# A change to a kernel

A Trainium2 kernel in raw Bass. Each change is traced through the code before it is run; then its result is given, and at the end why.

## The inputs

From the reference program:

~~~python
kernel_name = 'mk_metaformer_d4_conv_nchw256_r4_2789e0'
~~~

The reference program's inputs, by name, type and shape:

~~~text
x: float32 [4, 64, 16, 16]
L0_conv_W: float32 [64, 64]
L0_conv_b: float32 [64]
L0_ffn_Wr: float32 [64, 8]
L0_ffn_br: float32 [8]
L0_ffn_W1: float32 [8, 64, 128]
L0_ffn_b1: float32 [8, 128]
L0_ffn_W2: float32 [8, 128, 64]
L0_ffn_b2: float32 [8, 64]
L0_ffn_gamma: float32 [64]
L0_ffn_beta: float32 [64]
L1_conv_w1: float32 [64, 64, 1, 1]
L1_conv_b1: float32 [64]
L1_conv_w3: float32 [64, 64, 3, 3]
L1_conv_b3: float32 [64]
L1_conv_w5: float32 [64, 64, 5, 5]
L1_conv_b5: float32 [64]
L1_conv_wq: float32 [32, 64, 1, 1]
L1_conv_bq: float32 [32]
L1_conv_wk: float32 [32, 64, 1, 1]
L1_conv_bk: float32 [32]
L1_conv_wv: float32 [64, 64, 1, 1]
L1_conv_bv: float32 [64]
L1_conv_sigma: float32 []
L1_conv_ca_w1: float32 [4, 64, 1, 1]
L1_conv_ca_w2: float32 [64, 4, 1, 1]
L1_conv_sa_w: float32 [1, 2, 7, 7]
L1_conv_tail_w: float32 [64, 128, 1, 1]
L1_conv_tail_b: float32 [64]
L1_ffn_Wg: float32 [64, 8]
L1_ffn_bg: float32 [8]
L1_ffn_W1: float32 [8, 64, 256]
L1_ffn_b1: float32 [8, 256]
L1_ffn_W2: float32 [8, 256, 64]
L1_ffn_b2: float32 [8, 64]
L2_conv_conv_w: float32 [64, 256]
L2_conv_gamma: float32 [64]
L2_conv_beta: float32 [64]
L2_ffn_gate_w: float32 [64, 8]
L2_ffn_gate_b: float32 [8]
L2_ffn_W1: float32 [8, 64, 128]
L2_ffn_b1: float32 [8, 128]
L2_ffn_W2: float32 [8, 128, 64]
L2_ffn_b2: float32 [8, 64]
L3_conv_Wk: float32 [64, 64]
L3_conv_bk: float32 [64]
L3_conv_Wq: float32 [64, 64]
L3_conv_bq: float32 [64]
L3_conv_Wv: float32 [64, 64]
L3_conv_bv: float32 [64]
L3_conv_Wr: float32 [64, 64]
L3_conv_br: float32 [64]
L3_conv_w_dw: float32 [64, 2]
L3_ffn_gate_w: float32 [64, 8]
L3_ffn_gate_b: float32 [8]
L3_ffn_W1: float32 [8, 64, 128]
L3_ffn_b1: float32 [8, 128]
L3_ffn_W2: float32 [8, 128, 64]
L3_ffn_b2: float32 [8, 64]
~~~

## The kernel

This version passes the check below. Parts that the changes do not touch are left out, as marked.

~~~python
import math
import numpy as np
import concourse.bass as bass
from concourse import mybir
from contextlib import ExitStack
BATCH, CH, SIDE = 4, 64, 16
PIX = SIDE * SIDE
HALVES, INNER = 2, BATCH // 2
PART = HALVES * CH
PART_SCALE = 1024.0
COLS = INNER * PIX
TILES = COLS // 128
EXPERTS, TOP_K = 8, 2
HIDDEN = [128, 256, 128, 128]
# ... lines 15 to 17 left out
LN_EPS = [1e-6, 1e-5, 1e-5, 1e-6, 1e-5, 1e-6, 1e-5, 1e-6, 1e-5]
# ... lines 19 to 34 left out
        at, spans[pack] = 0, {}
# ... lines 36 to 40 left out
def metaformer(nc, a):
    F32, F16, BF16 = mybir.dt.float32, mybir.dt.float16, mybir.dt.bfloat16
    ALU, ACT, AX = mybir.AluOpType, mybir.ActivationFunctionType, mybir.AxisListType.X
    mm, tr = nc.tensor.matmul, nc.tensor.transpose
    act = nc.scalar.activation
    V, G = nc.vector, nc.gpsimd
    SPANS, WIDTHS = pack_plan()
    with ExitStack() as ctx:
        def sb(name, shape, dt=F32):
            return ctx.enter_context(nc.sbuf_tensor(name, shape, dt))
        def sem(name):
            return ctx.enter_context(nc.semaphore(name))
        both = [ctx.enter_context(nc.psum_tensor(f"banks{2 * i}{2 * i + 1}", [128, 1024], F32)) for i in range(2)]
        bank = [both[i // 2][:, (i % 2) * 512:(i % 2 + 1) * 512] for i in range(4)]
# ... lines 55 to 57 left out
        stage = [sb(f"w1_stage{l}", [128, EXPERTS * HIDDEN[l]]) for l in range(4)]
        w1_hi = [sb(f"w1_hi{l}", [128, EXPERTS * HIDDEN[l]], F16) for l in range(4)]
# ... lines 60 to 70 left out
        gauss = sb("gauss", [128, 2 * 2 * PIX])
        squares = sb("squares", [PART, COLS])
        rstd = sb("rstd", [PART, COLS])
        normed = 3 * [sb(f"normed{k}", [PART, COLS]) for k in range(3)]
# ... lines 75 to 81 left out
        term = [sb(f"term{i}", [PART, COLS]) for i in range(3)]
        total = sb("total", [PART, COLS])
        def P(p, name):
            o, w = SPANS[p][name]
            return pack[p][:, o:o + w]
        def chunk(t, j):
            return t[:, j * PIX:(j + 1) * PIX]
        def tile(t, i):
            return t[:, i * 128:(i + 1) * 128]
        names = """act_chain ao_ps att_exp att_in att_ps attn bn_ab bn_out bn_ps bn_rstd bn_stats bn_var
# ... lines 92 to 98 stand in the diff
            q_max q_ps q_sb qc_ps qc_sb qk_done qk_lin qk_sb qk_sq route_exp route_logits route_logits0
            route_parts routed route_rows route_shift route_transposed sa_in sa_map sa_ps small_loaded
            split_act split_lo split_pool tail toeplitz_loaded tok_a tok_d tok_ps v3_ps v3_rows
            v_hi v_lo v_rows v_rows_ps vtok vtok_ps w1_loaded0 w1_loaded1 w1_loaded2 w1_loaded3
            w1_split0 w1_split1 w1_split2 w1_split3 w2_loaded0 w2_loaded1 w2_loaded2 w2_loaded3 x_loaded
            x_ready y_ps z_ps z_rows""".split()
        S = {n: sem(n) for n in names}
        block = ctx.enter_context(nc.Block())
        @block.sync
        def _(sp):
            sp.dma_start(x_in[:, :], a["x"]).then_inc(S["x_loaded"], 16)
            sp.dma_start(pack["l0"][:, :], a["pack_l0"]).then_inc(S["l0_loaded"], 16)
            sp.dma_start(stage[0][:, :], a["w1_0"]).then_inc(S["w1_loaded0"], 16)
# ... lines 112 to 115 left out
            sp.dma_start(stage[1][:, :], a["w1_1"]).then_inc(S["w1_loaded1"], 16)
# ... lines 117 to 119 left out
            sp.dma_start(gauss[:, :], a["gauss"]).then_inc(S["gauss_loaded"], 16)
            for l in (2, 3):
                sp.dma_start(stage[l][:, :], a[f"w1_{l}"]).then_inc(S[f"w1_loaded{l}"], 16)
# ... lines 123 to 126 left out
                sp.dma_start(a["out"][:, j * PIX:(j + 1) * PIX], chunk(x[8], j)).then_inc(S["out_stored"], 16)
            sp.wait_ge(S["out_stored"], 32)
        mixer = [sb(f"mixer{i}", [128, COLS]) for i in range(6)]
        qnorm, rnorm, unit, t_rows = mixer[0:4]
        O, QK, gated, cbam, ao_n, nonlocal_ = mixer
        bn_relu = mixer[2]
        ekey, query, qtok = mixer[0], mixer[1], mixer[2:6]
# ... lines 134 to 141 stand in the diff
        sq_sim = sb("sq_sim", [128, BATCH * 512])
        x1_beta = sb("x1_beta", [PART, COLS])
        rt = {n: sb(f"rt_{n}", [128, 64]) for n in "logit shifted exp eq r oh1 rest oh2 mask picked weight rem less inverse".split()}
        rs_ = {n: sb(f"rts_{n}", [128, 8]) for n in "peak at peak2 sum inv".split()}
        parts = sb("parts", [128, TILES * 128], F16)
        rows = sb("rows", [128, COLS], F16)
# ... lines 148 to 166 left out
        fbias = sb("fbias", [128, 8])
        peak = sb("peak", [128, 8])
        Z = sb("Z", [128, 8])
        iZ = sb("iZ", [128, 8])
        spare = [buf[:, i * COLS:(i + 1) * COLS] for buf in hidden for i in range(2)]
        elev, lap = spare[0:3], spare[3:5]
        spare = [buf[:, i * COLS:(i + 1) * COLS] for buf in (relu_sim, sq_sim) for i in range(4)]
        y_sb = spare
        tok = dict(zip("v l1 l2 ek e0 e1 e2 value".split(), spare))
        qs = sb("qs", [128, 24])
        ctx_bd = sb("ctx_bd", [128, 256])
        mix_bd = sb("mix_bd", [128, 256])
        att_exp = sb("att_exp", [128, 6 * 64])
        att_peak, att_bias, att_z, att_inv = (sb(f"att_{n}", [128, 6]) for n in "peak bias z inv".split())
        mix_sum = sb("mix_sum", [128, 128])
# ... lines 182 to 187 stand in the diff
            return ap.rearrange("p (y x) -> p y x", x=SIDE)
        pads = [padded[h][:, :].rearrange("p (b y x) -> p b y x", b=INNER, y=PAD_SIDE) for h in range(2)]
        def spread_to(ap, n):
            g = ap.shape[1]
            return ap.unsqueeze(2).broadcast_to([ap.shape[0], g, n])
        def repeat(ap, n):
            return ap.unsqueeze(1).broadcast_to([ap.shape[0], n, ap.shape[1]])
        def g8(ap):
            return ap.rearrange("p (g e) -> p g e", e=8)
        class Steps:
            def __init__(self, eng, name):
                self.eng, self.sem, self.n = eng, S[name], 0
            def mark(self, ins):
                ins.then_inc(self.sem, 1)
                self.n += 1
                return self.n
            def link(self, ins):
                self.mark(ins)
                self.eng.wait_ge(self.sem, self.n)
# ... lines 207 to 221 left out
        def _(pe):
            def busy(n, out):
                cols = out.shape[-1]
                for _ in range(n):
                    mm(out, idle_work[:, 0:128], idle_work[:, 0:cols], start=True, stop=True)
# ... lines 227 to 238 left out
            def norm(k, src, ready):
                for j in range(INNER):
                    center(k, j, src, ready)
                averages(k)
            def x_ready(k):
                return lambda j: pe.wait_ge(S["x_ready"], x_count(k, j))
            def experts(l, k):
# ... lines 246 to 260 left out
                def up_straight(u, j):
                    e, f = divmod(u, fc)
                    at = e * HIDDEN[l] + f * 128
# ... lines 264 to 271 left out
                def up_split(u):
                    e, f = divmod(u, fc)
                    at = e * HIDDEN[l] + f * 128
# ... lines 275 to 287 left out
                def spread(e):
                    at, r = e // 2 * 128, slice(64 * (e % 2), 64 * (e % 2) + 32)
# ... lines 290 to 358 left out
                busy(5 if l == 1 else 8, bank[2][:, :])
            pe.wait_ge(S["idle_work_zero"], 1)
            busy(11, bank[0][:, :])
            pe.wait_ge(S["first_loaded"], 16)
            norm(0, x[0], lambda j: pe.wait_ge(S["x_loaded"], 16))
            for j in range(INNER):
                pe.wait_ge(S["l0_xn"], j + 1)
                for h in range(HALVES):
                    for m in range(2):
                        at = j * PIX + m * 128
# ... lines 369 to 382 stand in the diff
                        at = (2 * j + m) * 128 + 64 * h
                        last = mm(bank[5 + j][64 * h:64 * h + 64, 0:PIX], t_rows[:, at:at + 64],
# ... lines 385 to 393 stand in the diff
                average(3, j)
            busy(NORM_TAIL[3], bank[0][:, :])
            image = lambda ap: ap.rearrange("p (y x) -> p y x", x=SIDE)
            def queries_keys(j):
                pe.wait_ge(S["l1_loaded"], 16)
                pe.wait_ge(S["conv_out"], j + 1)
                for h in range(HALVES):
                    last = mm(qk_ps[j][64 * h:64 * h + 64, 0:PIX], P("l1", f"qk{h}"), chunk(O, j), start=True, stop=True)
                last.then_inc(S["qk_done"], 1)
            def channel_hidden(j):
                pe.wait_ge(S["ca_in"], j + 1)
                pe.wait_ge(S["ca_top"], j + 1)
                mm(gate_ps[j][0:8, 0:2], P("l1", "ca1"), stats[:, 2 * j:2 * j + 2], start=True, stop=True)\
                    .then_inc(S["ca_h"], 1)
            def channel_gates(j):
                pe.wait_ge(S["small_loaded"], 48)
                pe.wait_ge(S["ca_r"], j + 1)
                mm(gate_ps[j][:, 0:1], ca2[0:8, :], ca_in[:, j:j + 1], start=True, stop=True).then_inc(S["ca_s"], 1)
# ... lines 412 to 419 left out
            def distances(j):
# ... lines 421 to 423 left out
                for h in range(HALVES):
                    for m in range(2):
                        at = j * PIX + m * 128
# ... lines 427 to 432 left out
                    last = tr(tile(gate_ps[j], m), tile(gated, 2 * j + m), P("l0", "identity"))
                last.then_inc(S["c_tok"], 1)
            def spatial_gates(j):
                pe.wait_ge(S["toeplitz_loaded"], 16)
                pe.wait_ge(S["sa_in"], 2 * j + 2)
                for c in range(2):
                    for n in range(2):
                        for h in range(HALVES):
                            at = 8 * j + 4 * c + 2 * n + h
# ... lines 442 to 445 left out
            def attend(j, rows_=range(4)):
                pe.wait_ge(S["v_rows"], j + 1)
                pe.wait_ge(S["attn"], 2 * j + 2)
                for r in rows_:
                    for m in range(2):
                        for h in range(HALVES):
                            i = 2 * j + h
                            at = i * 512 + m * PIX + r
# ... lines 454 to 523 left out
            pe.wait_ge(S["ln_out"], 2 * 5 + 1)
            mm(by_row(y_ps[0]), P("l2", "w0"), in_rows[:, 0], start=True, stop=False)
            pe.wait_ge(S["ln_out"], 2 * 5 + 2)
# ... lines 527 to 532 left out
            for j in range(INNER):
                r = slice(64 * j, 64 * j + 64)
                mm(y_ps[j], z_rows[r, :], P("l2", "up")[r, :], start=False, stop=True).then_inc(S["y_ps"], 1)
            busy(6, bank[3][:, :])
            pe.wait_ge(S["bn_stats"], 1)
            mm(bank[4][:, 0:2], P("l2", "pair_mean"), bn[:, 6:8], start=True, stop=True).then_inc(S["bn_ps"], 1)
            busy(11, bank[3][:, :])
            norm(6, x[5], x_ready(5))
            experts(2, 6)
            norm(7, x[6], x_ready(6))
            U = normed[7]
            pe.wait_ge(S["l3_loaded"], 16)
            pe.wait_ge(S["gauss_loaded"], 16)
            pe.wait_ge(S["ln_out"], 16)
            for i in range(TILES):
                last = tr(tile(bank[3], i), tile(U, i), P("l0", "identity"))
            last.then_inc(S["vtok_ps"], 1)
# ... lines 550 to 558 stand in the diff
            last.then_inc(S["q_ps"], 1)
            def to_tokens(b, src):
# ... lines 561 to 573 stand in the diff
            to_tokens(2, lap[1])
# ... lines 575 to 586 stand in the diff
            for j in range(INNER):
                for v, (en, ln) in enumerate((("e0", "v"), ("e1", "l1"), ("e2", "l2"))):
                    for n in range(2):
                        for h in range(HALVES):
                            at = (2 * j + n) * 128 + 64 * h
                            last = mm(bank[6 + j][64 * h:64 * h + 64, v * 64:(v + 1) * 64], tok[en][:, at:at + 64],
                                      tok[ln][:, at:at + 64], start=n == 0, stop=n == 1)
                last.then_inc(S["att_ps"], 1)
                if j == 0:
                    pe.wait_ge(S["ctx_sb"], 2)
                    for b in range(INNER):
                        last = mm(bank[0][:, b * 64:(b + 1) * 64], ctx_bd[:, b * 128:(b + 1) * 128], wr_scaled[:, :],
# ... lines 599 to 602 left out
                last = tr(tile(bank[1], i), tile(qtok[3], i), P("l0", "identity"))
# ... lines 604 to 613 left out
        def _(sc):
            sc.dma_start(pack["first"][:, :], a["pack_first"]).then_inc(S["first_loaded"], 16)
            nc.scalar.preload_act_table_set(ROOTS)
            st = Steps(sc, "act_chain")
            def square(k, j):
                sc.wait_ge(S["ln_centered"], 2 * k + j + 1)
                act(chunk(squares, j), bank[4 + j][:, 0:PIX], ACT.Square).then_inc(S["ln_squared"], 1)
            def inverse_deviation(k, j):
                sc.wait_ge(S["ln_variance"], 2 * k + j + 1)
                act(chunk(rstd, j), bank[6 + j][:, 0:PIX], ACT.Abs_reciprocal_sqrt,
                    bias=P("first", "eps6" if LN_EPS[k] == 1e-6 else "eps5")).then_inc(S["ln_rstd"], 1)
            def norm(k):
                for j in range(INNER):
                    square(k, j)
                for j in range(INNER):
                    inverse_deviation(k, j)
            def split(k, l):
                sc.wait_ge(S["ln_out"], 2 * k + 1)
                act(chunk(split_x[0], 0)[0:64, :], chunk(normed[k], 0)[0:64, :], ACT.Copy).then_inc(S["split_act"], 1)
                nc.scalar.preload_act_table_set("gelu_and_others")
            def tanh_half(out, in_):
                return act(out, in_, ACT.Tanh, scale=0.5)
            def experts(l, between):
                fc, base = fc_of[l], unit_base[l]
                for u in range(NE * fc):
                    e, f = divmod(u, fc)
                    if u >= 3:
                        sc.wait_ge(S["moe_y"], base + u - 2)
                    sc.wait_ge(S["moe_hidden"], base + u + 1)
                    act(hidden[u % 3][:, :], both[u % 2][:, :], ACT.Gelu,
                        bias=P(f"l{l}", "e_b1")[:, e * fc + f:e * fc + f + 1]).then_inc(S["moe_gelu"], 1)
# ... lines 645 to 647 left out
                    if u and u % fc == 0 and (l == 0 or e < NE - 2):
                        sc.wait_ge(S["moe_y"], base + u)
                        act(y_sb[e], bank[4 + e % 2][:, :], ACT.Identity, bias=P(f"l{l}", "e_b2")[:, e:e + 1])\
                            .then_inc(S["moe_y_sb"], 1)
                    if l == 0 and u:
                        between(u)
                if l:
                    sc.wait_ge(S["moe_wide"], NE * l)
                    act(last_wide[:, :], bank[7][:, :], ACT.Copy).then_inc(S["last_wide"], 1)
                nc.scalar.preload_act_table_set(ROOTS)
            def route_exp(l):
                def step(u):
                    if u == 0:
                        sc.wait_ge(S["route_shift"], l)
                        tanh_half(rt["exp"][:, :], rt["shifted"][:, :]).then_inc(S["route_exp"], 1)
                return step
            sc.wait_ge(S["first_loaded"], 16)
            for j in range(INNER):
                square(0, j)
            for j in range(INNER):
                sc.wait_ge(S["l0_q"], j + 1)
                act(chunk(rnorm, j), chunk(qnorm, j), ACT.Abs_reciprocal_sqrt, scale=float(CH << 10))\
                    .then_inc(S["l0_rn"], 1)
            for j in range(INNER):
                inverse_deviation(0, j)
# ... lines 673 to 686 stand in the diff
            inverse_deviation(3, 0)
            square(3, 1)
            for j in range(INNER):
                if j:
                    inverse_deviation(3, 1)
                sc.wait_ge(S["ln_out"], 2 * 3 + j + 1)
                for h in range(HALVES):
                    act(pads[h][64 * h:64 * h + 64, j, 2:2 + SIDE, 2:2 + SIDE],
                        grid(chunk(normed[3], j)[64 * h:64 * h + 64, :]), ACT.Copy).then_inc(S["v_hi"], 1)
            nc.scalar.preload_act_table_set(EXPS)
            sc.wait_ge(S["pool_setup"], SETUP)
            def similarities(j):
                sc.wait_ge(S["neg_scale"], 1)
                marks = []
                for i in (2 * j, 2 * j + 1):
                    sc.wait_ge(S["dist"], i + 1)
                    cut = slice(i * 512, (i + 1) * 512)
                    marks.append(st.mark(act(simil[:, cut], bank[4 + i][:, :], ACT.Exp, scale=neg_scale[:, 0:1])))
                for i in (2 * j, 2 * j + 1):
                    cut = slice(i * 512, (i + 1) * 512)
                    sc.wait_ge(st.sem, marks[i - 2 * j])
                    act(attn[:, cut], simil[:, cut], ACT.Exp, bias=P("first", "minus_one")).then_inc(S["attn"], 1)
            def gate_pixels(j):
                sc.wait_ge(S["sa_ps"], j + 1)
                tanh_half(chunk(sa, j), gate_ps[j][:, 0:PIX]).then_inc(S["sa_map"], 1)
            for j in range(INNER):
                sc.wait_ge(S["conv_done"], j + 1)
                act(chunk(O, j), conv_ps[j][:, 0:PIX], ACT.Identity, bias=conv_b[:, 0:1],
                    accum_out=stats[:, 2 * j:2 * j + 1]).then_inc(S["conv_out"], 1)
                sc.wait_ge(S["qk_done"], j + 1)
                act(chunk(QK, j), qk_ps[j][:, 0:PIX], ACT.Identity, bias=P("l1", "qk_b")).then_inc(S["qk_sb"], 1)
                sc.wait_ge(S["qk_sb"], j + 1)
                for h in range(HALVES):
# ... lines 720 to 723 left out
                    if h == 0:
                        sc.wait_ge(S["ca_s"], j + 1)
                        tanh_half(ca[:, 2 * j:2 * j + 1], gate_ps[j][:, 0:1]).then_inc(S["ca_e"], 1)
# ... lines 727 to 732 left out
            split(4, 1)
            experts(1, route_exp(1))
            norm(5)
            sc.wait_ge(S["bn_var"], 1)
            act(bn[:, 13:14], bn[:, 11:12], ACT.Abs_reciprocal_sqrt, bias=P("first", "eps5")).then_inc(S["bn_rstd"], 1)
            sc.wait_ge(S["bn_ab"], 2)
            act(chunk(bn_relu, 1), bank[2][:, 0:PIX], ACT.Relu, bias=bn[:, 16:17], scale=bn[:, 14:15])\
                .then_inc(S["bn_out"], 1)
            norm(6)
            split(6, 2)
            experts(2, route_exp(2))
            norm(7)
# ... lines 745 to 764 stand in the diff
            act(qtok[2][:, :], qtok[1][:, :], ACT.Exp).then_inc(S["q_exp"], 1)
            for j in range(INNER):
                sc.wait_ge(S["att_in"], j + 1)
                for v in range(3):
                    c = 3 * j + v
                    act(att_exp[:, c * 64:(c + 1) * 64], bank[6 + j][:, v * 64:(v + 1) * 64], ACT.Exp,
                        scale=iZ[:, 2 + c:3 + c], bias=att_bias[:, c:c + 1], accum_out=att_z[:, c:c + 1])\
                        .then_inc(S["att_exp"], 1)
            sc.wait_ge(S["qc_ps"], 1)
            act(query[:, :], bank[1][:, :], ACT.Copy).then_inc(S["qc_sb"], 1)
            nc.scalar.preload_act_table_set(ROOTS)
            norm(8)
# ... lines 777 to 779 left out
        def _(ve):
            st = Steps(ve, "dve_chain")
            TT, TS, STT = V.tensor_tensor, V.tensor_scalar, V.scalar_tensor_tensor
            def rmax(out, in_):
                return V.tensor_reduce(out, in_, AX, ALU.max)
            def rsum(out, in_):
                return V.tensor_reduce(out, in_, AX, ALU.add)
            def norm_chunk(k, j):
                ve.wait_ge(S["ln_rstd"], 2 * k + j + 1)
                TT(chunk(normed[k], j), bank[4 + j][:, 0:PIX], chunk(rstd, j), ALU.mult).then_inc(S["ln_out"], 1)
            def norm(k):
                for j in range(INNER):
                    norm_chunk(k, j)
            def split_low(k, l, j):
                for h in ((0, 1), (1, 0))[j]:
# ... lines 795 to 799 left out
                    TT(chunk(split_x[h], j)[other, :], chunk(normed[k], j)[here, :], chunk(split_x[h], j)[here, :],
                       ALU.subtract).then_inc(S["split_lo"], 1)
# ... lines 802 to 814 left out
            def route(k, l):
# ... lines 816 to 824 left out
                rank, oh1, oh2, rest = P("l0", "rank"), rt["oh1"][:, :], rt["oh2"][:, :], rt["rest"][:, :]
                first_at_peak(rt["shifted"][:, :], 64, rank, oh1)
                without_first(rt["logit"][:, :], 64)
                t, less, inverse = (rt[name][:, :] for name in ("exp", "less", "inverse"))
# ... lines 829 to 854 left out
            def experts(l):
                base, k, terms = unit_base[l] + NE * fc_of[l], NE * (l - 1), (NE - 1) * l
                wide6, term6 = y_sb[NE - 2], term[(NE - 2) % 3]
                for e in range(NE - 2):
# ... lines 859 to 866 left out
                    TT(out[:, :], y_sb[e], bank[6 + e % 2][:, :], ALU.mult).then_inc(S["moe_term"], 1)
# ... lines 868 to 873 left out
                ve.wait_ge(st.sem, copied)
                STT(term6[:, :], bank[4 + (NE - 2) % 2][:, :], P(f"l{l}", "e_b2")[:, NE - 2:NE - 1], wide6,
                    ALU.add, ALU.mult).then_inc(S["moe_term"], 1)
                ve.wait_ge(st.sem, summed)
# ... lines 878 to 880 left out
                for j in range(INNER):
# ... lines 882 to 887 left out
                    TT(chunk(x[2 * l + 2], j), chunk(term[1], j), chunk(rest, j), ALU.add).then_inc(S["x_ready"], 1)
            V.memset(idle_work[:, :], 0.0).then_inc(S["idle_work_zero"], 1)
            parts_zero = st.mark(V.memset(parts[:, :], 0.0))
            ve.wait_ge(st.sem, parts_zero)
            def weights_hi(l):
                ve.wait_ge(S[f"w1_loaded{l}"], 16)
                V.tensor_copy(w1_hi[l][:, :], stage[l][:, :]).then_inc(S[f"w1_split{l}"], 1)
            def weights_lo(l):
                ve.wait_ge(S[f"w1_split{l}"], 1)
                TT(w1_lo[l][:, :], stage[l][:, :], w1_hi[l][:, :], ALU.subtract).then_inc(S[f"w1_split{l}"], 1)
            for j in range(INNER):
                ve.wait_ge(S["ln_variance"], j + 1)
                TS(chunk(qnorm, j), bank[6 + j][:, 0:PIX], 1e-16 / CH * LN_EPS[0], None, ALU.max).then_inc(S["l0_q"], 1)
            for j in range(INNER):
                ve.wait_ge(S["l0_rn"], j + 1)
# ... lines 903 to 920 stand in the diff
                STT(chunk(normed[1], j), bank[4 + j][:, 0:PIX], 1.0, chunk(rstd, j), ALU.mult, ALU.mult,
                    accum_out=usum[:, j:j + 1]).then_inc(S["ln_out"], 1)
                ve.wait_ge(S["ln_out"], 2 * 1 + j + 1)
                TS(routed[:, j * 16:(j + 1) * 16], P("l0", "router"), usum[:, j:j + 1], None, ALU.mult)\
                    .then_inc(S["routed"], 1)
            split_low(1, 0, 0)
            ve.wait_ge(S["route_logits0"], 1)
            s4 = lambda name: l0_small[name][:, 0:4]
            c4 = lambda name: g8(l0[name][:, :])
            st.link(STT(c4("logit"), g8(bank[7][:, 0:32]), 1.0 / PIX, repeat(P("l0", "router_b"), 4), ALU.mult, ALU.add))
            st.link(rmax(s4("peak"), c4("logit")))
            TT(c4("shifted"), c4("logit"), spread_to(s4("peak"), 8), ALU.subtract).then_inc(S["l0_exp_in"], 1)
            split_low(1, 0, 1)
            ve.wait_ge(S["l0_exp"], 1)
# ... lines 935 to 937 left out
            st.link(TT(c4("prob"), c4("prob"), spread_to(s4("inv"), 8), ALU.mult))
            st.link(rsum(l0_small["load"][:, :], l0["prob"][:, :].rearrange("p (g e) -> p e g", e=8)))
            st.link(TS(l0_small["load"][:, :], l0_small["load"][:, :], float(PIX), 1e-30, ALU.mult, ALU.max))
            st.link(V.reciprocal(l0_small["scale"][:, :], l0_small["load"][:, :]))
            capacity = float(math.ceil(BATCH * PIX * 1.25 / NE))
            st.link(TS(l0_small["scale"][:, :], l0_small["scale"][:, :], capacity, 1.0, ALU.mult, ALU.min))
            st.link(TT(c4("scaled"), c4("prob"), repeat(l0_small["scale"][:, :], 4), ALU.mult))
            st.link(rmax(s4("peak2"), c4("scaled")))
            TT(c4("shifted2"), c4("scaled"), spread_to(s4("peak2"), 8), ALU.subtract).then_inc(S["l0_exp_in"], 1)
            ve.wait_ge(S["l0_exp"], 2)
            exp_of(l0["prob2"][:, :], 32)
            st.link(rsum(s4("sum2"), c4("prob2")))
# ... lines 950 to 996 stand in the diff
            ve.wait_ge(st.sem, x1b)
            for j in range(INNER):
                norm_chunk(2, j)
                ve.wait_ge(S["ln_out"], 2 * 2 + j + 1)
                STT(chunk(x[2], j), chunk(normed[2], j), P("l0", "gamma"), chunk(x1_beta, j), ALU.mult, ALU.add)\
                    .then_inc(S["x_ready"], 1)
            ve.wait_ge(S["borders_zero"], 2)
            for j in range(INNER):
                norm_chunk(3, j)
                for h in range(HALVES):
                    ve.wait_ge(S["v_hi"], 2 * j + h + 1)
                    here, other = slice(64 * h, 64 * h + 64), slice(64 - 64 * h, 128 - 64 * h)
                    win = lambda rows_: pads[h][rows_, j, 2:2 + SIDE, 2:2 + SIDE]
                    TT(win(other), grid(chunk(normed[3], j)[here, :]), win(here), ALU.subtract).then_inc(S["v_lo"], 1)
            ve.wait_ge(S["l1_loaded"], 16)
            st.link(TS(neg_scale[:, :], P("l1", "sigma"), P("l1", "sigma"), -2.0, ALU.mult, ALU.mult))
            V.reciprocal(neg_scale[:, :], neg_scale[:, :]).then_inc(S["neg_scale"], 1)
            weights_hi(1)
            weights_lo(1)
            def gate_channels(j):
                mean, top = stats[:, 2 * j:2 * j + 1], stats[:, 2 * j + 1:2 * j + 2]
                tanh, gate = ca[:, 2 * j:2 * j + 1], ca[:, 2 * j + 1:2 * j + 2]
                ve.wait_ge(S["conv_out"], j + 1)
                rmax(top, chunk(O, j)).then_inc(S["ca_top"], 1)
                TS(mean, mean, 1.0 / PIX, None, ALU.mult).then_inc(S["ca_in"], 1)
# ... lines 1022 to 1026 left out
                for h in range(HALVES):
                    V.tensor_copy(chunk(R[h], j)[0:32, :], chunk(QK, j)[64 * h:64 * h + 32, :]).then_inc(S["qk_lin"], 1)
# ... lines 1029 to 1032 left out
                TS(chunk(gated, j), chunk(O, j), gate, None, ALU.mult).then_inc(S["gated_c"], 1)
# ... lines 1034 to 1038 left out
            def token_features(j):
                ve.wait_ge(S["c_tok"], j + 1)
                by_group = gate_ps[j][:, 0:PIX].rearrange("p (g c) -> p g c", c=64)
# ... lines 1042 to 1102 left out
            STT(chunk(x[5], 0), chunk(bn_relu, 0), 0.0, chunk(x[4], 0), ALU.max, ALU.add).then_inc(S["x_ready"], 1)
# ... lines 1104 to 1111 left out
            ve.wait_ge(S["ln_out"], 16)
            st.link(rmax(pk(2), pairs(normed[7][:, :])))
            TS(fbias[:, 2:2 + 4:3], pk(2), -1.0, None, ALU.mult).then_inc(S["field_bias"], 1)
# ... lines 1115 to 1118 left out
            STT(fbias[:, 0:2], peak[:, 0:2], -1.0, P("l3", "bk").broadcast_to([128, 2]), ALU.mult, ALU.add)\
                .then_inc(S["field_bias"], 1)
            for j in range(INNER):
# ... lines 1122 to 1124 left out
                for v in range(2):
                    V.tensor_copy(chunk(lap[v], j), chunk(bank[4 + j], v)).then_inc(S["lap_sb"], 1)
                ve.wait_ge(st.sem, st.n)
                ve.wait_ge(S["lap_sb"], 2 * j + 2)
                TS(fbias[:, c:c + 2], peak[:, c:c + 2], -1.0, None, ALU.mult).then_inc(S["field_bias"], 1)
            ve.wait_ge(S["q_ps"], 1)
            g64 = lambda t: t.rearrange("p (g c) -> p g c", c=64)
            q_added = st.mark(TT(g64(qtok[0][:, :]), g64(bank[1][:, :]), repeat(P("l3", "bq_row"), 8), ALU.add))
            ve.wait_ge(S["v3_ps"], 1)
            TT(g64(tok["value"][:, :]), g64(bank[2][:, :]), repeat(P("l3", "bv_row"), 8), ALU.add).then_inc(S["v3_rows"], 1)
            ve.wait_ge(st.sem, q_added)
            rmax(qs[:, 0:8], g64(qtok[0][:, :])).then_inc(S["q_max"], 1)
            for n, (b, name) in enumerate(((7, "l1"), (2, "l2"))):
                ve.wait_ge(S["tok_ps"], 3 + n)
# ... lines 1139 to 1147 stand in the diff
            ve.wait_ge(S["q_exp"], 1)
            st.link(rsum(qs[:, 8:16], g64(qtok[2][:, :])))
            V.reciprocal(qs[:, 16:24], qs[:, 8:16]).then_inc(S["q_inv"], 1)
            for j in range(INNER):
                c = slice(3 * j, 3 * j + 3)
                ve.wait_ge(S["att_ps"], j + 1)
                st.link(rmax(att_peak[:, c], g64(bank[6 + j][:, 0:192])))
                STT(att_bias[:, c], att_peak[:, c], -1.0, iZ[:, 2 + 3 * j:5 + 3 * j], ALU.mult, ALU.mult)\
# ... lines 1156 to 1161 left out
            for j in range(INNER):
# ... lines 1163 to 1167 left out
                mine = mix_sum[:, j * 64:(j + 1) * 64]
                for v in range(3):
                    e, inv = att_exp[:, (3 * j + v) * 64:(3 * j + v + 1) * 64], att_inv[:, 3 * j + v:3 * j + v + 1]
# ... lines 1171 to 1184 left out
        def _(po):
# ... lines 1186 to 1201 left out
            G.tensor_tensor(sig2[:, :], P("l1", "cb1"), P("l1", "cb3"), ALU.add).then_inc(S["pool_chain"], 1)
            po.wait_ge(S["pool_chain"], 1)
            setup.link(G.tensor_tensor(conv_b[:, :], sig2[:, :], P("l1", "cb5"), ALU.add))
            setup.link(G.tensor_scalar(P("l1", "tail0"), P("l1", "tail0"), 0.5, None, ALU.mult))
            po.wait_ge(S["conv_loaded"], 48)
            taps = conv5[:, :].rearrange("p (y x o) -> p y x o", y=5, x=5)
            t3 = conv3[:, :].rearrange("p (y x o) -> p y x o", y=3, x=3)
# ... lines 1209 to 1211 left out
            po.wait_ge(S["pool_chain"], 4)
            G.tensor_tensor(taps[:, 2, 2, :], taps[:, 2, 2, :], conv1[:, :], ALU.add).then_inc(S["pool_chain"], 1)
            po.wait_ge(S["pool_chain"], 5)
            G.tensor_copy(conv_hi[:, :], conv5[:, :]).then_inc(S["conv_split"], 1)
# ... lines 1216 to 1218 left out
            def corner_parts():
                po.wait_ge(S["l2_loaded"], 16)
                G.tensor_tensor(part[0], w[0], w[1], ALU.add).then_inc(S["corner_w"], 1)
                G.tensor_tensor(part[1], w[0], w[1], ALU.subtract).then_inc(S["corner_w"], 1)
                G.tensor_tensor(part[2], w[1], w[0], ALU.subtract).then_inc(S["corner_w"], 1)
            def corners_01():
                po.wait_ge(S["corner_w"], 3)
                G.tensor_tensor(corner[0], part[0], w[2], ALU.add).then_inc(S["corner_w"], 1)
                G.tensor_tensor(corner[1], part[1], w[2], ALU.subtract).then_inc(S["corner_w"], 1)
            def corners_23():
                G.tensor_tensor(corner[2], part[2], w[2], ALU.subtract).then_inc(S["corner_w"], 1)
                G.tensor_tensor(corner[3], w[2], part[0], ALU.subtract).then_inc(S["corner_w"], 1)
            def gated_recall():
                po.wait_ge(S["l3_loaded"], 16)
                G.tensor_tensor(bias_out[:, :], P("l3", "br"), P("l3", "dw0"), ALU.mult).then_inc(S["pool_setup"], 1)
                G.tensor_tensor(wr_scaled[:, :], P("l3", "wr"), P("l3", "dw0_row"), ALU.mult)\
                    .then_inc(S["pool_setup"], 1)
            def split(k, l):
                for j, h in ((0, 1), (1, 1), (1, 0)):
# ... lines 1238 to 1243 stand in the diff
                    if e:
                        po.wait_ge(S["moe_total"], before + e)
                    po.wait_ge(S["moe_term"], (NE - 1) * (l - 1) + e + 1)
                    G.tensor_tensor(total[:, :], (total if e else x[2 * l + 1])[:, :], term[e % 3][:, :], ALU.add)\
                        .then_inc(S["moe_total"], 1)
                    for work in between[e:e + 1]:
# ... lines 1250 to 1255 stand in the diff
            accumulate(2)
            g64 = lambda t: t.rearrange("p (g c) -> p g c", c=64)
            po.wait_ge(S["q_max"], 1)
            G.tensor_tensor(g64(qtok[1][:, :]), g64(qtok[0][:, :]), spread_to(qs[:, 0:8], 64), ALU.subtract)\
                .then_inc(S["q_in"], 1)
            po.wait_ge(S["q_exp"], 1)
            po.wait_ge(S["q_inv"], 1)
            G.tensor_tensor(g64(qtok[3][:, :]), g64(qtok[2][:, :]), spread_to(qs[:, 16:24], 64), ALU.mult)\
                .then_inc(S["q_sb"], 1)
            split(8, 3)
# ... lines 1266 to 1307 left out
def kernel(**inputs):
# ... lines 1309 to 1374 left out
    at = np.arange(SIDE)[:, None] - np.arange(SIDE)[None, :] + 15
# ... lines 1376 to 1388 left out
~~~

## The check

Each version is built for the chip and then run in the instruction-level simulator with its race detector on. The run must end, and the outputs must be finite and agree with the reference within bounds. A version can fail by a data race, a semaphore race, a deadlock, NaN or inf, wrong values, a read of memory that it has not written, or a refusal by the build. The simulator fills memory that was never written with NaN and refuses most reads of bytes that still belong to an earlier tile.

## Change 1, to the kernel above

~~~diff
--- before.py
+++ after.py
@@ -92,7 +92,7 @@
             borders_zero c_tok ca_e ca_h ca_in ca_r ca_s ca_top cbam_done conv_done conv_loaded
             conv_out conv_split corner_w ctx_ps ctx_sb dist dve_chain e_key e_lev field_bias final_ps
             first_loaded gated_c gauss_loaded idle_work_zero k_ps l0_exp l0_exp_in l0_loaded l0_mixed
-            l0_q l0_relu l0_rn l0_sim l0_simsq l0_t l0_t_rows l0_term l0_weight l0_xn
+            l0_part l0_q l0_relu l0_rn l0_sim l0_simsq l0_t l0_t_rows l0_term l0_weight l0_xn
             l1_loaded l2_loaded l3_loaded lap_ps lap_sb last_wide ln_centered ln_out ln_rstd ln_squared
             ln_variance mix_ps mix_w moe_gelu moe_hidden moe_term moe_total moe_wide moe_y
             moe_y_first moe_y_sb neg_scale nonlocal_in ones_set out_stored pool_chain pool_setup q_exp q_in q_inv
@@ -134,8 +134,8 @@
         usum = sb("usum", [128, INNER])
         ones = sb("ones", [128, 128])
         routed = sb("routed", [128, INNER * 16])
-        l0 = {n: sb(f"l0_{n}", [128, 32]) for n in "logit shifted prob scaled shifted2 prob2 shifted3 exp3 picked".split()}
-        l0_small = {n: sb(f"l0s_{n}", [128, 8]) for n in "peak sum inv load scale peak2 sum2 inv2 peak3 sum3 inv3".split()}
+        l0 = {n: sb(f"l0_{n}", [128, 32]) for n in "logit shifted prob scaled shifted2 prob2 shifted3 first second".split()}
+        l0_small = {n: sb(f"l0s_{n}", [128, 8]) for n in "peak sum inv load scale peak2 sum2 inv2 peak3 behind tanh half".split()}
         l0_weight = sb("l0_weight", [128, INNER * EXPERTS])
         l0_b2s = sb("l0_b2s", [128, INNER])
         relu_sim = sb("relu_sim", [128, BATCH * 512])
@@ -182,6 +182,8 @@
         wr_scaled = sb("wr_scaled", [128, 64])
         bias_out = sb("bias_out", [128, 1])
         SETUP = 9
+        L0_ON_POOL = 2
+        L0_POOL_STEPS = 2 + L0_ON_POOL
         ROOTS, EXPS = "abs_reciprocal_sqrt_and_small", "exp_and_others"
         NE = EXPERTS
         def grid(ap):
@@ -369,14 +371,15 @@
                         last = mm(bank[2 * j + h][:, m * PIX:(m + 1) * PIX], unit[64 * h:64 * h + 64, at:at + 128],
                                   chunk(unit, j)[64 * h:64 * h + 64, :], start=True, stop=True)
                     last.then_inc(S["l0_sim"], 1)
-            pe.wait_ge(S["l0_loaded"], 16)
-            pe.wait_ge(S["ln_out"], 2)
-            for i in range(TILES):
-                last = mm(tile(bank[4], i), tile(normed[0], i), P("l0", "W"), start=True, stop=True)
-            last.then_inc(S["l0_t"], 1)
-            busy(9, bank[7][:, :])
-            pe.wait_ge(S["l0_t_rows"], 1)
-            for j in range(INNER):
+                if j == 0:
+                    pe.wait_ge(S["l0_loaded"], 16)
+                pe.wait_ge(S["ln_out"], j + 1)
+                for i in (2 * j, 2 * j + 1):
+                    last = mm(tile(bank[4], i), tile(normed[0], i), P("l0", "W"), start=True, stop=True)
+                last.then_inc(S["l0_t"], 1)
+            busy(2, bank[7][:, :])
+            for j in range(INNER):
+                pe.wait_ge(S["l0_t_rows"], j + 1)
                 pe.wait_ge(S["l0_simsq"], 2 * j + 2)
                 for m in range(2):
                     for h in range(HALVES):
@@ -385,9 +388,11 @@
                                   sq_sim[:, (2 * j + h) * 512 + m * PIX:(2 * j + h) * 512 + (m + 1) * PIX],
                                   start=m == 0, stop=m == 1)
                 last.then_inc(S["l0_mixed"], 1)
+                if j == 0:
+                    busy(2, bank[7][:, :])
             norm(1, x[1], x_ready(1))
             experts(0, 1)
-            norm(2, total, lambda j: pe.wait_ge(S["l0_term"], 2 * (NE - 1) + j + 1))
+            norm(2, total, lambda j: pe.wait_ge(S["l0_term"], 2 * (NE - 1 - L0_ON_POOL) + j + 1))
             for j in range(INNER):
                 center(3, j, x[2], x_ready(2))
                 busy(2, bank[0][:, :])
@@ -550,9 +555,13 @@
             mm(bank[0][:, :], P("l3", "wk"), U[:, :], start=True, stop=True).then_inc(S["k_ps"], 1)
             pe.wait_ge(S["vtok"], 1)
             for j in range(INNER):
+                levels = lambda t: t.rearrange("p (v n) -> p v n", v=2)
                 for n in range(2):
-                    last = mm(bank[4 + j][:, :], tile(tok["v"], 2 * j + n), gauss[:, n * 512:(n + 1) * 512],
-                              start=n == 0, stop=n == 1)
+                    lone, shared = ((slice(0, 80), slice(176, 256))[n], slice(80, 176))
+                    for cut in ((lone, shared), (shared, lone))[n]:
+                        last = mm(levels(bank[4 + j][:, :])[:, :, cut], tile(tok["v"], 2 * j + n),
+                                  levels(gauss[:, n * 512:(n + 1) * 512])[:, :, cut],
+                                  start=n == 0 or cut == lone, stop=n == 1 or cut == lone)
                 last.then_inc(S["lap_ps"], 1)
             for i in range(TILES):
                 last = mm(tile(bank[1], i), tile(U, i), P("l3", "wq"), start=True, stop=True)
@@ -561,13 +570,13 @@
                 for i in range(TILES):
                     last = tr(tile(bank[b], i), tile(src, i), P("l0", "identity"))
                 last.then_inc(S["tok_ps"], 1)
+            pe.wait_ge(S["e_lev"], 2)
+            to_tokens(6, elev[0])
             pe.wait_ge(S["e_key"], 2)
             to_tokens(0, ekey)
             for i in range(TILES):
                 last = mm(tile(bank[2], i), tile(U, i), P("l3", "wv"), start=True, stop=True)
             last.then_inc(S["v3_ps"], 1)
-            pe.wait_ge(S["e_lev"], 2)
-            to_tokens(6, elev[0])
             pe.wait_ge(S["lap_sb"], 4)
             to_tokens(7, lap[0])
             pe.wait_ge(S["v3_rows"], 1)
@@ -575,12 +584,13 @@
             pe.wait_ge(S["e_lev"], 6)
             to_tokens(3, elev[1])
             to_tokens(4, elev[2])
-            pe.wait_ge(S["tok_a"], 1)
+            pe.wait_ge(S["tok_a"], 2)
             for j in range(INNER):
                 for n in range(2):
-                    i = 2 * j + n
-                    last = mm(bank[5][:, j * 128:(j + 1) * 128], tile(tok["value"], i), tile(tok["ek"], i),
-                              start=n == 0, stop=n == 1)
+                    for h in range(HALVES):
+                        at = (2 * j + n) * 128 + 64 * h
+                        last = mm(bank[5][64 * h:64 * h + 64, j * 64:(j + 1) * 64], tok["value"][:, at:at + 64],
+                                  tok["ek"][:, at:at + 64], start=n == 0, stop=n == 1)
             last.then_inc(S["ctx_ps"], 1)
             pe.wait_ge(S["tok_a"], 4)
             pe.wait_ge(S["tok_d"], 2)
@@ -673,14 +683,19 @@
             for i in range(BATCH):
                 sc.wait_ge(S["l0_sim"], i + 1)
                 act(relu_sim[:, i * 512:(i + 1) * 512], bank[i][:, :], ACT.Relu).then_inc(S["l0_relu"], 1)
+            sc.wait_ge(S["w1_loaded0"], 16)
+            act(w1_hi[0][:, :], stage[0][:, :], ACT.Copy).then_inc(S["w1_split0"], 1)
             norm(1)
             split(1, 0)
             def image_routing(u):
-                if u in (0, 2, 3):
-                    n = (0, 2, 3).index(u)
+                if u in (0, 2):
+                    n = (0, 2).index(u)
                     sc.wait_ge(S["l0_exp_in"], n + 1)
-                    a_in, a_out = (("shifted", "prob"), ("shifted2", "prob2"), ("shifted3", "exp3"))[n]
+                    a_in, a_out = (("shifted", "prob"), ("shifted2", "prob2"))[n]
                     tanh_half(l0[a_out][:, :], l0[a_in][:, :]).then_inc(S["l0_exp"], 1)
+                elif u == 4:
+                    sc.wait_ge(S["l0_exp_in"], 3)
+                    tanh_half(l0_small["tanh"][:, 0:4], l0_small["behind"][:, 0:4]).then_inc(S["l0_exp"], 1)
             experts(0, image_routing)
             norm(2)
             square(3, 0)
@@ -745,20 +760,21 @@
             nc.scalar.preload_act_table_set(EXPS)
             sc.wait_ge(S["vtok_ps"], 1)
             act(tok["v"][:, :], bank[3][:, :], ACT.Copy).then_inc(S["vtok"], 1)
+            sc.wait_ge(S["field_bias"], 1)
+            for j in range(INNER):
+                act(chunk(elev[0], j), chunk(normed[7], j), ACT.Exp, bias=fbias[:, 2 + 3 * j:3 + 3 * j],
+                    accum_out=Z[:, 2 + 3 * j:3 + 3 * j]).then_inc(S["e_lev"], 1)
             for j in range(INNER):
                 sc.wait_ge(S["field_bias"], 2)
                 act(chunk(ekey, j), chunk(bank[0], j), ACT.Exp, bias=fbias[:, j:j + 1], accum_out=Z[:, j:j + 1])\
                     .then_inc(S["e_key"], 1)
-            for j in range(INNER):
-                act(chunk(elev[0], j), chunk(normed[7], j), ACT.Exp, bias=fbias[:, 2 + 3 * j:3 + 3 * j],
-                    accum_out=Z[:, 2 + 3 * j:3 + 3 * j]).then_inc(S["e_lev"], 1)
             for j in range(INNER):
                 sc.wait_ge(S["field_bias"], 3 + j)
                 for v in range(2):
                     c = 2 + 3 * j + 1 + v
                     act(chunk(elev[1 + v], j), chunk(lap[v], j), ACT.Exp, bias=fbias[:, c:c + 1],
                         accum_out=Z[:, c:c + 1]).then_inc(S["e_lev"], 1)
-            for n, (b, name) in enumerate(((0, "ek"), (6, "e0"), (3, "e1"), (4, "e2"))):
+            for n, (b, name) in enumerate(((6, "e0"), (0, "ek"), (3, "e1"), (4, "e2"))):
                 sc.wait_ge(S["tok_ps"], (1, 2, 5, 6)[n])
                 act(tok[name][:, :], bank[b][:, :], ACT.Copy).then_inc(S["tok_a"], 1)
             sc.wait_ge(S["q_in"], 1)
@@ -903,18 +919,22 @@
                 STT(chunk(unit, j), bank[4 + j][:, 0:PIX], 32.0, chunk(rnorm, j), ALU.mult, ALU.mult)\
                     .then_inc(S["l0_xn"], 1)
             norm(0)
-            ve.wait_ge(S["l0_loaded"], 16)
-            ve.wait_ge(S["l0_t"], 1)
-            TT(t_rows[:, :].rearrange("p (g c) -> p g c", c=64), bank[4][:, :].rearrange("p (g c) -> p g c", c=64),
-               repeat(P("l0", "b_row"), 8), ALU.add).then_inc(S["l0_t_rows"], 1)
-            for i in range(BATCH):
+            def squared(i):
                 ve.wait_ge(S["l0_relu"], i + 1)
                 cut = slice(i * 512, (i + 1) * 512)
                 TT(sq_sim[:, cut], bank[i][:, :], relu_sim[:, cut], ALU.mult).then_inc(S["l0_simsq"], 1)
+            def rows_with_bias(j):
+                ve.wait_ge(S["l0_t"], j + 1)
+                by_group = lambda t: chunk(t, j).rearrange("p (g c) -> p g c", c=64)
+                TT(by_group(t_rows), by_group(bank[4]), repeat(P("l0", "b_row"), 4), ALU.add).then_inc(S["l0_t_rows"], 1)
+            ve.wait_ge(S["l0_loaded"], 16)
+            for j in range(INNER):
+                squared(2 * j)
+                rows_with_bias(j)
+                squared(2 * j + 1)
             for j in range(INNER):
                 ve.wait_ge(S["l0_mixed"], j + 1)
                 TT(chunk(x[1], j), bank[5 + j][:, 0:PIX], chunk(x[0], j), ALU.add).then_inc(S["x_ready"], 1)
-            weights_hi(0)
             weights_lo(0)
             for j in range(INNER):
                 ve.wait_ge(S["ln_rstd"], 2 * 1 + j + 1)
@@ -950,47 +970,45 @@
             st.link(V.reciprocal(s4("inv2"), s4("sum2")))
             st.link(TT(c4("prob2"), c4("prob2"), spread_to(s4("inv2"), 8), ALU.mult))
             st.link(rmax(s4("peak3"), c4("prob2")))
-            TT(c4("shifted3"), c4("prob2"), spread_to(s4("peak3"), 8), ALU.subtract).then_inc(S["l0_exp_in"], 1)
-            ve.wait_ge(S["l0_exp_in"], 3)
+            st.link(TT(c4("shifted3"), c4("prob2"), spread_to(s4("peak3"), 8), ALU.subtract))
             rank4, eq4, r4 = (t[:, 0:32] for t in (P("l0", "rank"), rt["eq"], rt["r"]))
             first_at_peak(l0["shifted3"][:, :], 32, P("l0", "rank"), rt["oh1"][:, 0:32])
             without_first(l0["prob2"][:, :], 32)
-            t3, less, inverse = l0["exp3"][:, :], rt["less"][:, 0:32], rt["inverse"][:, 0:32]
-            ve.wait_ge(S["l0_exp"], 3)
-            st.mark(TS(less, t3, -1.0, 1.0, ALU.mult, ALU.add))
+            TT(s4("behind"), rs_["peak2"][:, 0:4], s4("peak3"), ALU.subtract).then_inc(S["l0_exp_in"], 1)
             st.link(TT(g8(eq4), g8(rt["rest"][:, 0:32]), spread_to(rs_["peak2"][:, 0:4], 8), ALU.is_equal))
-            st.mark(V.reciprocal(inverse, less))
             st.link(TT(r4, eq4, rank4, ALU.mult))
-            st.mark(STT(t3, t3, 1.0, inverse, ALU.add, ALU.mult))
             st.link(rmax(rs_["at"][:, 0:4], g8(r4)))
             st.link(TT(g8(rt["oh2"][:, 0:32]), g8(r4), spread_to(rs_["at"][:, 0:4], 8), ALU.is_equal))
-            st.link(TT(rt["mask"][:, 0:32], rt["oh1"][:, 0:32], rt["oh2"][:, 0:32], ALU.add))
-            st.link(TT(l0["picked"][:, :], rt["mask"][:, 0:32], l0["exp3"][:, :], ALU.mult))
-            st.link(rsum(s4("sum3"), c4("picked")))
-            st.link(V.reciprocal(s4("inv3"), s4("sum3")))
-            by_half = l0["picked"][:, :].rearrange("p (b h e) -> p b h e", b=INNER, h=2)
-            inv_half = s4("inv3").rearrange("p (b h) -> p b h", h=2)
+            ve.wait_ge(S["l0_exp"], 3)
+            st.link(TS(s4("half"), s4("tanh"), 0.5, None, ALU.mult))
+            half = spread_to(s4("half"), 8)
+            st.mark(STT(c4("second"), half, 0.5, g8(rt["oh2"][:, 0:32]), ALU.add, ALU.mult))
+            st.link(STT(c4("first"), half, 0.5, g8(rt["oh1"][:, 0:32]), ALU.subtract, ALU.mult))
             for h in range(HALVES):
                 r = slice(64 * h, 64 * h + 64)
-                TT(g8(l0_weight[r, :]), by_half[r, :, h, :], spread_to(inv_half[r, :, h], 8), ALU.mult)\
-                    .then_inc(S["l0_weight"], 1)
+                mine = [l0[name][r, :].rearrange("p (b h e) -> p b h e", b=INNER, h=2)[:, :, h, :]
+                        for name in ("second", "first")]
+                TT(g8(l0_weight[r, :]), *mine, ALU.subtract).then_inc(S["l0_weight"], 1)
             ve.wait_ge(S["l0_weight"], 2)
-            for j in range(INNER):
-                b2s = l0_b2s[:, j:j + 1]
-                st.link(TT(b2s, l0_weight[:, j * 8 + NE - 1:j * 8 + NE], P("l0", "e_b2")[:, NE - 1:NE], ALU.mult))
-                st.mark(TS(chunk(term[0], j), chunk(normed[1], j), b2s, None, ALU.add))
-            ve.wait_ge(st.sem, st.n)
-            for e in range(NE):
+            weight = lambda e, j: l0_weight[:, j * 8 + e:j * 8 + e + 1]
+            for e in range(L0_ON_POOL, NE):
                 if e < NE - 1:
                     ve.wait_ge(S["moe_y_sb"], e + 1)
                 else:
                     ve.wait_ge(S["moe_y"], NE)
-                y = y_sb[e] if e < NE - 1 else bank[4 + e % 2]
                 for j in range(INNER):
-                    if e:
-                        ve.wait_ge(S["l0_term"], 2 * (e - 1) + j + 1)
-                    STT(chunk(total, j), chunk(y, j), l0_weight[:, j * 8 + e:j * 8 + e + 1],
-                        chunk(total if e else term[0], j), ALU.mult, ALU.add).then_inc(S["l0_term"], 1)
+                    if e == L0_ON_POOL:
+                        TS(chunk(total, j), chunk(y_sb[e], j), weight(e, j), None, ALU.mult).then_inc(S["l0_term"], 1)
+                        continue
+                    if e == NE - 1:
+                        ve.wait_ge(S["l0_part"], INNER * L0_POOL_STEPS - INNER + j + 1)
+                        ve.wait_ge(S["l0_term"], 2 * (e - 1 - L0_ON_POOL) + j + 1)
+                        st.link(TT(chunk(total, j), chunk(total, j), chunk(term[0], j), ALU.add))
+                    else:
+                        ve.wait_ge(S["l0_term"], 2 * (e - 1 - L0_ON_POOL) + j + 1)
+                    y = y_sb[e] if e < NE - 1 else bank[4 + e % 2]
+                    STT(chunk(total, j), chunk(y, j), weight(e, j), chunk(total, j), ALU.mult, ALU.add)\
+                        .then_inc(S["l0_term"], 1)
             x1b = st.mark(TS(x1_beta[:, :], x[1][:, :], P("l0", "beta"), None, ALU.add))
             ve.wait_ge(S["conv_split"], 1)
             TT(conv_lo[:, :], conv5[:, :], conv_hi[:, :], ALU.subtract).then_inc(S["conv_split"], 1)
@@ -1139,9 +1157,10 @@
                 V.tensor_copy(tok[name][:, :], bank[b][:, :]).then_inc(S["tok_d"], 1)
             ve.wait_ge(S["pool_setup"], SETUP + 2)
             ve.wait_ge(S["ctx_ps"], 1)
-            diag = lambda t, h: t[64 * h:64 * h + 64, 0:256].rearrange("p (b c) -> p b c", b=2)[:, :, 64 * h:64 * h + 64]
             for h in range(HALVES):
-                V.tensor_copy(diag(ctx_bd, h), diag(bank[5], h)).then_inc(S["ctx_sb"], 1)
+                r = slice(64 * h, 64 * h + 64)
+                by_pair = ctx_bd[r, 0:256].rearrange("p (b c) -> p b c", b=2)[:, :, 64 * h:64 * h + 64]
+                V.tensor_copy(by_pair, bank[5][r, 0:128].rearrange("p (b c) -> p b c", b=2)).then_inc(S["ctx_sb"], 1)
             ve.wait_ge(S["e_key"], 2)
             ve.wait_ge(S["e_lev"], 6)
             st.link(V.reciprocal(iZ[:, :], Z[:, :]))
@@ -1238,6 +1257,24 @@
                     po.wait_ge(S["ln_out"], 2 * k + j + 1)
                     r = slice(64 * h, 64 * h + 64)
                     G.tensor_copy(chunk(split_x[h], j)[r, :], chunk(normed[k], j)[r, :]).then_inc(S["split_pool"], 1)
+            def l0_part():
+                po.wait_ge(S["l0_weight"], 2)
+                steps = 0
+                for j in range(INNER):
+                    G.tensor_tensor(l0_b2s[:, j:j + 1], l0_weight[:, j * 8 + NE - 1:j * 8 + NE],
+                                    P("l0", "e_b2")[:, NE - 1:NE], ALU.mult).then_inc(S["l0_part"], 1)
+                steps += INNER
+                for j in range(INNER):
+                    po.wait_ge(S["l0_part"], j + 1)
+                    G.tensor_scalar(chunk(term[0], j), chunk(normed[1], j), l0_b2s[:, j:j + 1], None, ALU.add)\
+                        .then_inc(S["l0_part"], 1)
+                for e in range(L0_ON_POOL):
+                    po.wait_ge(S["moe_y_sb"], e + 1)
+                    for j in range(INNER):
+                        po.wait_ge(S["l0_part"], steps + j + 1)
+                        G.scalar_tensor_tensor(chunk(term[0], j), chunk(y_sb[e], j), l0_weight[:, j * 8 + e:j * 8 + e + 1],
+                                               chunk(term[0], j), ALU.mult, ALU.add).then_inc(S["l0_part"], 1)
+                    steps += INNER
             def accumulate(l, between=()):
                 before = SUM_ON_POOL * (l - 1)
                 for e in range(SUM_ON_POOL):
@@ -1250,6 +1287,7 @@
                         work()
             po.wait_ge(S["conv_split"], 1)
             split(1, 0)
+            l0_part()
             split(4, 1)
             accumulate(1, (corner_parts, corners_01, corners_23, gated_recall))
             split(6, 2)
~~~

### Trace

1. The hunks, in order.
   - The semaphore `l0_part` is added.
   - `l0` and `l0_small` lose `exp3`, `picked`, `sum3`, `inv3` and gain `first`, `second`, `behind`, `tanh`, `half`.
   - `L0_ON_POOL = 2` gives `L0_POOL_STEPS = 4`.
   - PE layer 0: the `W` matmuls into bank 4 run per chunk j, and `l0_t` and `l0_t_rows` count to 2.
   - PE `norm(2)` takes a new `l0_term` count.
   - The Gaussian matmuls are cut into `lone` and `shared` columns.
   - The token transposes are reordered.
   - The context matmuls write only diagonal blocks in bank 5.
   - ACT takes over `w1_hi[0]`, the third tanh shrinks, and `e_lev` and `e_key` swap.
   - DVE interleaves `squared` and `rows_with_bias`, uses a sigmoid for the top two, and sums experts 2 to 7.
   - DVE changes the `ctx_bd` copy, and Pool gains `l0_part()`.

2. Bank 4 in layer 0. Can the j=0 tiles overwrite centered data still in use? Tiles 0 and 1 fill columns 0:256 after `ln_out >= 1`. That is the completion of `norm_chunk(0,0)`, the last reader of bank 4's centered chunk. Chunk 1 lives in bank 5. Tiles 2 and 3 fill columns 256:512 after `ln_out >= 2`. The bytes are safe.

3. The same bank seen as a bank. DVE `rows_with_bias(0)` reads columns 0:256 after `l0_t >= 1`, and PE then writes columns 256:512. Does a wait separate them? PE's tiles 2 and 3 wait only on `l0_xn >= 2` and `ln_out >= 2`, both earlier than the read, so no semaphore orders the pair. The Trainium skill's PSUM page says a collision needs simultaneous access to one bank and quadrant, disjoint columns included. Between tile 1 and tile 2, PE issues four fp32 `unit` similarity matmuls of 256 columns. DVE's read covers 256 columns and needs `l0_t` 1 and one `squared(0)`, whose input is the first of the four similarity banks. The read therefore tends to end while PE is still on banks 2 and 3. The bytes are disjoint; a bank overlap is possible but not expected. This stays an open risk.

4. Remaining layer 0 order. `l0_simsq` follows squared 0, 1, 2, 3; PE j=0 waits 2 and j=1 waits 4. `l0_t_rows` 1 and 2 cover t_rows chunks 0 and 1, and the read `at = (2*j+m)*128+64*h` stays in chunk j. The mixes write banks 5 and 6. `busy(2, bank[7])` follows `ln_out >= 2`, so `ln_rstd` 2 and its bank 7 read are complete; DVE's earlier `qnorm` read precedes `l0_xn`. The next `center` into bank 4 follows `x_ready`, hence both row reads on DVE. This closes.

5. `w1_hi[0]`: ACT waits `w1_loaded0 >= 16`, copies, and makes `w1_split0` 1. `weights_lo(0)` waits 1 and makes it 2. The semaphore keeps the same two increments in the same order. A Copy is filler in every activation set.

6. Routing. `l0_exp_in` reaches 1, 2, 3; ACT answers at u = 0, 2, 4. The third is `behind = peak2 - peak3`, both in `prob2` units. Was `peak2` complete? The old `is_equal` read `peak2` and `rest` with no wait on the DVE chain after `without_first`, only a wait on ACT, so that helper must end linked. `shifted3` is now linked, replacing the wait on `l0_exp_in`.
   With d = `behind`, the old weights are 1/(1+e^d) and e^d/(1+e^d). New: half = 0.5·tanh(d/2), `second` = (half+0.5)·oh2, `first` = (half−0.5)·oh1, and their difference gives the same pair. `second` is marked and the link on `first` waits for both. ACT u=4 waits on DVE work needing only `l0_exp` 2 from u=2, so there is no cycle.

7. Pool counts. The two products make `l0_part` 1, 2. The adds wait 1, 2 and make 3, 4. With steps = 2, e=0 waits 3, 4 and makes 5, 6. With steps = 4, e=1 waits 5, 6 and makes 7, 8. DVE waits 2·4−2+j+1 = 7, 8 before reading `term[0]`. All increments are Pool's, and each Q7 core works on its own partitions. The operands are all SBUF, with `[128,1]` scalars. Inputs: `l0_weight` after 2, `normed[1]` already consumed by DVE, `y_sb[e]` after `moe_y_sb` e+1. The buffers are rewritten only after DVE's waits of 7 and 8, so the reuse is ordered.

8. DVE sum. e=2 writes `total` and makes `l0_term` 1, 2; e=3 waits 1, 2; e=6 makes 9, 10; e=7 waits 9, 10, adds `term[0]` under a link, then adds bank 5 and makes 11, 12. PE waits 2·(7−2)+j+1 = 11, 12. `center(2,1)` enters bank 5 only after 12. Expert 0 and 1 enter once through Pool. The total agrees.

9. Pool stalls in `l0_part()` before `split(4,1)`. Its needs come from DVE routing and ACT's early units, neither of which needs a later Pool step on printed lines.

10. Gaussian flags. n=0: lone 0:80 starts and stops, then shared 80:176 starts. n=1: shared comes first without a start, so its bits are still set and it adds; then lone 176:256 starts, which clears bits but not data. On the PSUM page's rule every column ends right. It needs `gauss` to be zero beyond three image rows: row 4 against row 8, row 11 against row 7. The construction of `gauss` is left out; the cut is symmetric and fits radius 3.

11. Token order. `tok_ps`: bank 6 is 1, bank 0 is 2, bank 7 is 3, bank 2 is 4, then 5 and 6. ACT waits (1,2,5,6) and DVE waits 3 and 4, matching. `ek` is now `tok_a` 2, which PE waits for. Elev[0] needs only `field_bias` 1, issued first.

12. Context. In bank 5, h=0 and h=1 use different quadrants; for each j, n=0 starts and n=1 adds. The j=1 start clears bits after j=0 is complete. `bank[5][r, 0:128]` split as (b c) lands at `ctx_bd` columns b·128+64h, the former diagonal. DVE's lap reads of bank 5 precede `lap_sb` 4.

13. Forecast: counts, values and reuse hold. The riskiest new access is DVE's read of bank 4 columns 0:256 beside PE's later tiles 2 and 3. The bytes are disjoint, and four matmuls on banks 2 and 3 lie between. A strict bank-level ordering rule would turn it into B; the hidden Gaussian band is the smaller risk. A pass is the likelier result.

Verdict before the run: it passes the check (chance of passing: 64 in 100).

### Result

The version was refused by the build.

~~~text
ValueError: I-2271: Engine Pool is invalid for TensorScalarPtr instruction. Must be DVE. A scalar_tensor_tensor runs only on the Vector engine (DVE), and the compiler refuses the program. Use nc.vector.scalar_tensor_tensor
  line 1424, in kernel: metaformer(nc, aps)
  line 1203, in metaformer: @block.gpsimd
  line 1290, in _: l0_part()
  line 1275, in l0_part: G.scalar_tensor_tensor(chunk(term[0], j), chunk(y_sb[e], j), l0_weight[:, j * 8 + e:j * 8 + e + 1],
~~~

## Trying a fix

The build refuses one instruction of `l0_part()`: `G.scalar_tensor_tensor`, which lowers to `TensorScalarPtr` and, by the message, must be on DVE. `G` is `nc.gpsimd`, so the refusal comes at the first pass with e = 0, j = 0, before any simulation. The change set it off by moving experts 0 and 1 to Pool with DVE's fused multiply and add. The `G.tensor_scalar` above it, also with a `[128,1]` scalar, was built without complaint. A repair must supply product and sum as separate Pool instructions, somewhere to keep the product, and new counts. The product can replace `y_sb[e]`, which no other printed reader in layer 0 needs now that DVE starts at `L0_ON_POOL`. Moving the step to DVE would undo the purpose. No other printed Pool line has this call.

~~~diff
--- before.py
+++ after.py
@@ -184,5 +184,5 @@
         SETUP = 9
         L0_ON_POOL = 2
-        L0_POOL_STEPS = 2 + L0_ON_POOL
+        L0_POOL_STEPS = 2 + 2 * L0_ON_POOL
         ROOTS, EXPS = "abs_reciprocal_sqrt_and_small", "exp_and_others"
         NE = EXPERTS
@@ -1272,7 +1272,11 @@
                     po.wait_ge(S["moe_y_sb"], e + 1)
                     for j in range(INNER):
+                        G.tensor_scalar(chunk(y_sb[e], j), chunk(y_sb[e], j), l0_weight[:, j * 8 + e:j * 8 + e + 1],
+                                        None, ALU.mult).then_inc(S["l0_part"], 1)
+                    steps += INNER
+                    for j in range(INNER):
                         po.wait_ge(S["l0_part"], steps + j + 1)
-                        G.scalar_tensor_tensor(chunk(term[0], j), chunk(y_sb[e], j), l0_weight[:, j * 8 + e:j * 8 + e + 1],
-                                               chunk(term[0], j), ALU.mult, ALU.add).then_inc(S["l0_part"], 1)
+                        G.tensor_tensor(chunk(term[0], j), chunk(term[0], j), chunk(y_sb[e], j), ALU.add)\
+                            .then_inc(S["l0_part"], 1)
                     steps += INNER
             def accumulate(l, between=()):
~~~

Both replacement forms are already built on Pool. Products make `l0_part` 5, 6 and sums wait for those and make 7, 8; expert 1 makes 9 to 12. DVE's expression becomes 12-2+j+1, so 11 and 12, the final sums. `y_sb` is rewritten only in later layers, behind that wait. What remains is what the refusal hid: the shared bank 4 of layer 0, the narrowed Gaussian columns, and any left-out reader of `y_sb`. A pass is somewhat likelier than not. Chance of passing: 68 in 100.

The patched version failed with a data race.

~~~text
PsumBankConflict: PSUM bank conflict (core 0): DVE READ(bank4) and the earlier PE WRITE(bank4) both use PSUM bank 4, partitions 0-31, and nothing orders them: the earlier instruction is PE instruction #32 and engine DVE is only synchronized with PE instructions through #26. Two engines may not access one 2048-byte PSUM bank within the same 32-partition quadrant at the same time, reads included and whether or not their bytes overlap (here partitions 0-127 on PE and 0-127 on DVE): the bank is one single-ported RAM per partition and the hardware does not arbitrate. On trn2 the NEFF runs to completion and NRT reports TRAINIUM_NC_ERROR_TYPE_PSUM_COLLISION (NRT_EXEC_COMPLETED_WITH_ERR, code 1004), a colliding read can return corrupted data and a colliding Activation or DVE write is mostly dropped; measured for every pairing of a PE write, an Activation read or write and a DVE read or write in one block, clean across quadrants and across banks. Order the two with a semaphore wait, or put them on different banks. (neuron-cc's scheduler fences such pairs, in a pass concourse does not run; Til
~~~

### A second try, on top of the first

The first fault is gone: the program was built and ran, and a second one that the refusal hid now shows. It is the one step 3 left open. The message, cut at its end, has DVE reading bank 4 with PE known only through #26, beside PE write #32. Taking #26 as tile 1, which signals `l0_t` 1, four `unit` matmuls and tiles 2 and 3 lead to #32. `rows_with_bias(0)` waits for `l0_t` 1 alone; PE enters tiles 2 and 3 on `ln_out` 2, signalled before that read. Splitting the `W` matmuls per chunk set it off. A repair can put the read before tile 2. Bank 5 for the second chunk would meet the first mix there; a PE wait for `l0_t_rows` 1 orders the pair and keeps the split.

~~~diff
--- before.py
+++ after.py
@@ -375,4 +375,6 @@
                     pe.wait_ge(S["l0_loaded"], 16)
                 pe.wait_ge(S["ln_out"], j + 1)
+                if j:
+                    pe.wait_ge(S["l0_t_rows"], 1)
                 for i in (2 * j, 2 * j + 1):
                     last = mm(tile(bank[4], i), tile(normed[0], i), P("l0", "W"), start=True, stop=True)
~~~

With the wait, tiles 2 and 3 follow the read of columns 0:256, and `rows_with_bias(1)` still follows `l0_t` 2. No cycle arises: that read needs `l0_t` 1, `norm(0)` and `squared(0)`, whose `l0_sim` 1 PE signalled in its pass j = 0. No count changes. The race stopped the run early, so the Pool sums, the routing and the Gaussian columns remain untested and may hide another fault; the traced orders there hold, which favours a pass. Chance of passing: 76 in 100.

The patched version passed the check.

The passing run confirms both cures together: Pool issues its product and sum separately, and PE enters tiles 2 and 3 after DVE's read of bank 4. The first cure alone got past the build but not the race. The patched version was not run on a chip. It gives up the freedom to run tiles 2 and 3 beside that read, which one shared bank never allowed, and keeps both experts on Pool.

## Why change 1 failed

The rule that decides the refusal comes from the message: a `scalar_tensor_tensor` runs only on the Vector engine. In the lines shown of the kernel before the change, it is issued through `STT`, bound to `V`, while Pool uses `tensor_tensor`, `tensor_scalar` and `tensor_copy`. No semaphore count or PSUM access plays a part in that refusal.

The second fault has the rule that step 3 took from the Trainium skill's PSUM page: two engines may not access one bank and quadrant at once, even at disjoint columns, and the hardware does not arbitrate. The order has to come from a wait, not from likely timing. Before the change, all four `W` tiles were written before the only signal of `l0_t`, so the one DVE read of those tiles came after all of them.

On a chip. The build refuses this version, so no program exists and nothing reaches a chip.

The trace in hindsight. Step 7 went wrong. It settled the operands with "The operands are all SBUF, with `[128,1]` scalars", checking memory and shape but never whether Pool may issue this opcode. The printed sign was that `scalar_tensor_tensor` appeared on Pool for the first time, while other calls in view went through `V`. That is a warning, not the rule, which came with the message.

Its counts to 8 were right for the code as written; with separate products the patched version counts to 12. Step 8's `l0_term` counts 1 to 12 are right for `L0_ON_POOL = 2`.

Step 3 found the missing wait on bank 4, but its "not expected" rested on likely timing, and step 13 forecast a pass on it. The first try's run reported that very pair. In the patched version PE waits for `l0_t_rows` 1 before tile 2.

To carry over. When a change moves arithmetic from Vector to Pool, check each opcode for the new engine as well as its operands' memory and shape: a `scalar_tensor_tensor` is refused on Pool. When a change splits a signal over one PSUM bank, make sure that waits order the other engine's read and the next write wherever they share a 32-partition quadrant of the bank, whatever the columns and the likely timing.
